# A change to a kernel

A Trainium2 kernel in raw Bass. Each change is traced through the code before it is run; then its result is given, and at the end why.

## The inputs

From the reference program:

~~~python
kernel_name = 'mk_adj_ffn_d1_adj_r2_46e2ec'
~~~

The reference program's inputs, by name, type and shape:

~~~text
x: float32 [64, 128, 128]
adj: float32 [128, 128]
L0_gnn_W1: float32 [128, 256]
L0_gnn_W2: float32 [256, 512]
L0_gnn_W3: float32 [512, 128]
L0_ffn_gate_w: float32 [128, 8]
L0_ffn_gate_b: float32 [8]
L0_ffn_w1: float32 [8, 128, 512]
L0_ffn_b1: float32 [8, 512]
L0_ffn_w2: float32 [8, 512, 128]
L0_ffn_b2: float32 [8, 128]
~~~

## The kernel

This version passes the check below. Parts that the changes do not touch are left out, as marked.

~~~python
from contextlib import ExitStack
import concourse.bass as bass
from concourse import mybir
P = 128
ALU = mybir.AluOpType
ACT = mybir.ActivationFunctionType
F32 = mybir.dt.float32
F32R = mybir.dt.float32r
BF16 = mybir.dt.bfloat16
U32 = mybir.dt.uint32
AX_X = mybir.AxisListType.X
LN_EPS = 1e-5
INF_TO = 10000.0
CAPACITY_FACTOR = 1.25
ROW_MEAN, ROW_RSTD, ROW_PROB, ROW_TOKEN, ROW = P, P + 1, P + 2, P + 3, P + 4
def uses(g):
    return g // 2 + 1
def adj_gnn_moe_kernel(nc, x, adj, gnn_w1, gnn_w2, gnn_w3, gate_w, gate_b, w1, b1, w2, b2, out):
    B, N, D = x.shape
    H1, H2 = gnn_w1.shape[1], gnn_w2.shape[1]
    E, _, F = w1.shape
    T = B * N
    CAP = -(-int(CAPACITY_FACTOR * T) // E)
    assert N == P and D == P and gnn_w3.shape[1] == P and float(int(CAPACITY_FACTOR * T)) == CAPACITY_FACTOR * T
    GB = 4
    NG = B // GB
    W = GB * P
    J1, J2 = H1 // P, H2 // P
    FC = F // P
    NT = CAP // P
    HEAD = 2
    BACK = 2
    BLOCKS = [[(e, 0, HEAD), (e + 1, 0, HEAD)] for e in range(0, E, 2)]
    BLOCKS += [[(e, t, 4)] for e in range(E) for t in range(HEAD, NT, 4)]
    e_end, t_end, _ = BLOCKS.pop()[0]
    BLOCKS += [[(e_end, t_end, 2)], [(e_end, t_end + 2, 2)]]
    NB = len(BLOCKS)
    HEADS = E // 2
    TILES = [sum(nt for _, _, nt in pieces) for pieces in BLOCKS]
    RING = 6
    YR = 6
    CLEARS = 4
    NO_TOKEN = float(2 * T)
    DROP = float(1 << 20)
    assert W == 512 and NG % 2 == 0 and NG >= 12 and J2 == 4 and E % 2 == 0 and 4 <= E <= NG - 6 and (NT - HEAD) % 4 == 0 and BACK * W <= CAP - HEAD * P and CAP % P == 0 and E * CAP % (CLEARS * P * GB) == 0 and J1 == 2 and FC == 4 and HEADS <= RING - 2 and NB >= HEADS + 6
    slots = nc.dram_tensor("slots", (E * CAP, ROW), F32, kind="Internal").ap()
# ... lines 47 to 49 left out
    with ctx:
        def sb(name, shape, dt=F32):
            return ctx.enter_context(nc.sbuf_tensor(name, shape, dt))
        def sem(name):
            return ctx.enter_context(nc.semaphore(name))
        ident = sb("ident", [P, P])
        adj_sb = sb("adj_sb", [P, P])
        adj_sq = sb("adj_sq", [P, P])
        at_f = sb("at_f", [P, P])
        at_h = sb("at_h", [P, P], F32R)
        at_l = sb("at_l", [P, P], F32R)
        gw1 = sb("gw1", [P, H1])
        gw1_h = sb("gw1_h", [P, H1], F32R)
        gw1_l = sb("gw1_l", [P, H1], F32R)
        gw2 = sb("gw2", [P, J1, H2])
        gw2_h = sb("gw2_h", [P, J1, H2], F32R)
# ... lines 66 to 71 left out
        before = sb("before", [P, P], BF16)
# ... lines 73 to 77 left out
        b1_in = sb("b1_in", [E * FC, P])
# ... lines 79 to 82 left out
        mv1 = sb("mv1", [P, GB, 2])
        ve1 = sb("ve1", [P, GB])
        rstd1 = sb("rstd1", [P, GB])
        xn = sb("xn", [P, GB, D])
        ax_h = sb("ax_h", [P, W], F32R)
        ax_l = sb("ax_l", [P, W], F32R)
        h1 = sb("h1", [P, GB, H1])
        ah_h = sb("ah_h", [P, J1, W], F32R)
# ... lines 91 to 117 left out
        w1_l = sb("w1_l", [P, E, F], F32R)
        w2_sb = sb("w2_sb", [P, E, FC, P])
        b2_sb = sb("b2_sb", [P, E, P])
        taken = [sb(f"taken{i}", [P, 4, ROW]) for i in range(RING)]
        xe = sb("xe", [P, 4, D])
        xe_h = sb("xe_h", [P, W], F32R)
        xe_l = sb("xe_l", [P, W], F32R)
        hid = sb("hid", [P, FC, W])
        y_bias = [sb(f"y_bias{i}", [P, 4, D]) for i in range(2)]
        y = [sb(f"y{i}", [P, 4, D]) for i in range(YR)]
# ... lines 128 to 131 left out
        banks = [ctx.enter_context(nc.psum_tensor(f"bank{i}", [P, W], F32)) for i in range(8)]
        ps_a, ps_b, ps_d, ps_e, ps_f, ps_s = banks[0], banks[1:3], banks[3:5], banks[5], banks[6], banks[7]
        ps_logit = ps_s[:, 0:GB * E].rearrange("p (g e) -> p g e", g=GB)
        ps_count = ps_s[:, GB * E:2 * GB * E].rearrange("p (g e) -> p g e", g=GB)
        ps_base = ps_s[:, 2 * GB * E:2 * GB * E + E]
        ps_t, ps_h, ps_y = ps_a, banks[1:5], banks[5:7]
        adj_in, gw1_in, gw2_in, gw3_in, small_in = sem("adj_in"), sem("gw1_in"), sem("gw2_in"), sem("gw3_in"), sem("small_in")
        x_in = [sem(f"x_in{i}") for i in range(2)]
        row_in = [sem(f"row_in{i}") for i in range(2)]
        w1_come = [sem(f"w1_come{i}") for i in range(2)]
        w2_come = sem("w2_come")
        taken_in = [sem(f"taken_in{i}") for i in range(RING)]
        slots_clear, x1_out = sem("slots_clear"), [sem(f"x1_out{i}") for i in range(2)]
        scattered = [sem(f"scattered{i}") for i in range(2)]
        res_out = [sem(f"res_out{i}") for i in range(YR)]
        consts, no_row_set, sq_done, at_done, at_split = sem("consts"), sem("no_row_set"), sem("sq_done"), sem("at_done"), sem("at_split")
        w_high, w_low, b1_done, b1_set = sem("w_high"), sem("w_low"), sem("b1_done"), sem("b1_set")
        ve1_set, rstd1_set, xn_set = sem("ve1_set"), sem("rstd1_set"), sem("xn_set")
        a_done, ax_h_set, ax_l_set = sem("a_done"), sem("ax_h_set"), sem("ax_l_set")
        b_done, h1_set = sem("b_done"), sem("h1_set")
        c_done, ah_h_set, ah_l_set = sem("c_done"), sem("ah_h_set"), sem("ah_l_set")
        d_done, h2_h_set, h2_l_set = sem("d_done"), sem("h2_h_set"), sem("h2_l_set")
        e_done, u_t_set, u_done, u_h_set, u_l_set = sem("e_done"), sem("u_t_set"), sem("u_done"), sem("u_h_set"), sem("u_l_set")
        f_done, x1_set = sem("f_done"), sem("x1_set")
        ve2_set, rstd2_set, xn2_set = sem("ve2_set"), sem("rstd2_set"), sem("xn2_set")
        t_done, xn2_t_set, logit_done = sem("t_done"), sem("xn2_t_set"), sem("logit_done")
        below_set, expo_set, prob_set = sem("below_set"), sem("expo_set"), sem("prob_set")
        chosen_set, count_done, slot_set = sem("chosen_set"), sem("count_done"), sem("slot_set")
        room_set = sem("room_set")
        ln1_link, ln2_link, route_link, slot_link = sem("ln1_link"), sem("ln2_link"), sem("route_link"), sem("slot_link")
        w1_h_set, w1_l_set = sem("w1_h_set"), sem("w1_l_set")
        shift_set, xe_set, xt_done, xe_h_set, xe_l_set = sem("shift_set"), sem("xe_set"), sem("xt_done"), sem("xe_h_set"), sem("xe_l_set")
        hid_done, hid_set = sem("hid_done"), sem("hid_set")
        y_done, y_read, y_set, res_set = sem("y_done"), sem("y_read"), sem("y_set"), sem("res_set")
        y_cut_set, y_inf_set, y_fixed = sem("y_cut_set"), sem("y_inf_set"), sem("y_fixed")
        block = ctx.enter_context(nc.Block())
        def pieces_before(n):
            return sum(len(p) for p in BLOCKS[:n])
        def loads_of(n):
            return 16 * sum(len(BLOCKS[m]) for m in range(n % RING, n + 1, RING))
        def results_before(n):
            return 16 * sum(TILES[m] for m in range(n % YR, n, YR))
        def halves(n):
            return range(TILES[n] // 2)
        def halves_before(n):
            return sum(len(halves(m)) for m in range(n))
        def y_place(n, h):
            at = halves_before(n) + h
            if n < 2:
                return ps_y[n], 2 * h * P
            return (ps_s, *ps_y)[(at - halves_before(2)) % 3], 0
        def spans(n):
            at = 0
            for e, t0, nt in BLOCKS[n]:
                yield e, t0, at, nt
                at += nt
        @block.sync
        def _(sp):
            def load_x(g):
                src = x_rows[g * W:(g + 1) * W, :].rearrange("(b n) d -> n b d", b=GB)
                sp.dma_start(xin[g % 2][:, :, :], src).then_inc(x_in[g % 2], 16)
            def load_row(g):
                src = x_rows[g * W:(g + 1) * W, :].rearrange("(b n) d -> n b d", b=GB)
                sp.dma_start(row[g % 2][:, :, 0:D], src).then_inc(row_in[g % 2], 16)
            def load_weights(e):
                if e >= 2:
                    sp.wait_ge(w1_l_set, e - 1)
                sp.dma_start(w1_in[e % 2][:, :], w1[e:e + 1, :, :].rearrange("e d f -> d (e f)")
                             ).then_inc(w1_come[e % 2], 16)
                sp.dma_start(w2_sb[:, e, :, :], w2[e:e + 1, :, :].rearrange("e (c p) d -> p (e c) d", p=P)
                             ).then_inc(w2_come, 16)
            load_x(0)
            sp.dma_start(adj_sb[:, :], adj).then_inc(adj_in, 16)
            sp.dma_start(gw1[:, :], gnn_w1).then_inc(gw1_in, 16)
            load_x(1)
            sp.dma_start(gw2[:, :, :], gnn_w2.rearrange("(j p) h -> p j h", p=P)).then_inc(gw2_in, 16)
            sp.dma_start(gw3[:, :, :], gnn_w3.rearrange("(j p) h -> p j h", p=P)).then_inc(gw3_in, 16)
            load_row(0)
            sp.dma_start(gate_sb[:, :], gate_w).then_inc(small_in, 16)
            sp.dma_start(gate_bb[:, :], gate_b.partition_broadcast(P)).then_inc(small_in, 16)
            sp.dma_start(b1_in[:, :], b1.rearrange("e (c p) -> (e c) p", p=P)).then_inc(small_in, 16)
            def clear_slots(part, parts):
                rows = E * CAP // parts
                dst = slots[part * rows:(part + 1) * rows, :]
                sp.dma_start(dst.rearrange("(p n g) c -> p n (g c)", p=P, g=GB),
                             no_row[:, :, :].rearrange("p g c -> p (g c)").unsqueeze(1)
                             .to_broadcast([P, rows // (P * GB), GB * ROW])).then_inc(slots_clear, 16)
            sp.wait_ge(xn_set, GB)
            load_x(2)
            sp.wait_ge(no_row_set, 2)
            clear_slots(0, CLEARS)
            sp.wait_ge(xn_set, 2 * GB)
            load_x(3)
            for part in range(1, CLEARS):
                clear_slots(part, CLEARS)
            def load_taken(n):
                for e, t0, at, nt in spans(n):
                    src = slots[e * CAP + t0 * P:e * CAP + (t0 + nt) * P, :].rearrange("(t p) c -> p t c", p=P)
                    sp.dma_start(taken[n % RING][:, at:at + nt, :], src).then_inc(taken_in[n % RING], 16)
# ... lines 231 to 260 left out
        def _(pool):
            nc.gpsimd.memset(ident[:, :], 0.0).then_inc(consts, 1)
            pool.wait_ge(consts, 1)
            nc.gpsimd.affine_select(out=ident[:, :], in_=ident[:, :], compare_op=ALU.not_equal, fill=1.0,
# ... lines 265 to 267 left out
            def power1(g):
                pool.wait_ge(ve1_set, g + 1)
                nc.gpsimd.tensor_tensor(rstd1[:, :], ve1[:, :], minus_half[:, :], ALU.pow).then_inc(rstd1_set, 1)
# ... lines 271 to 279 left out
            nc.gpsimd.iota(rank[:, :], pattern=[[-1, E]], base=E, channel_multiplier=0,
                           allow_small_or_imprecise_dtypes=True).then_inc(consts, 1)
            nc.gpsimd.iota(first_slot[:, :], pattern=[[CAP, E]], base=0, channel_multiplier=0,
                           allow_small_or_imprecise_dtypes=True).then_inc(consts, 1)
            nc.gpsimd.iota(token_no[:, :], pattern=[[P, GB]], base=0, channel_multiplier=1,
                           allow_small_or_imprecise_dtypes=True).then_inc(consts, 1)
            nc.gpsimd.memset(chosen[0][:, GB, :], 0.0).then_inc(consts, 1)
            def scatter(g):
                pool.wait_ge(slots_clear, 16 * CLEARS)
                pool.wait_ge(x1_out[g % 2], 16 * uses(g))
                pool.wait_ge(slot_set, g + 1)
                for j in range(GB):
                    nc.gpsimd.indirect_dma_start(
                        out=slots, out_offset=bass.IndirectOffsetOnAxis(slot_no[g % 2][:, j:j + 1], 0),
                        in_=row[g % 2][:, j, :], in_offset=None,
                        bounds_check=E * CAP - 1, oob_is_err=False).then_inc(scattered[g % 2], 16)
            def power2(g):
                pool.wait_ge(ve2_set, g + 1)
                nc.gpsimd.tensor_tensor(row[g % 2][:, :, ROW_RSTD], ve2[:, :], minus_half[:, :], ALU.pow
                                        ).then_inc(rstd2_set, 1)
            def heads_loaded():
                for n in range(HEADS):
                    pool.wait_ge(taken_in[n % RING], loads_of(n))
            def step(i):
                if i > 0:
                    power2(i - 1)
                if i + 3 < NG:
                    power1(i + 3)
                if i in (8, 12):
                    nc.gpsimd.drain()
                if 0 < i < NG - 1:
                    scatter(i - 1)
# ... lines 312 to 318 left out
            def results(n):
                if n == 0:
                    pool.wait_ge(x1_out[0], 16 * NG // 2)
                    pool.wait_ge(x1_out[1], 16 * NG // 2)
                for h in halves(n):
                    pool.wait_ge(res_set, halves_before(n) + h + 1)
                    for t in range(2 * h, 2 * h + 2):
                        nc.gpsimd.indirect_dma_start(
                            out=out_rows, out_offset=bass.IndirectOffsetOnAxis(res_row[n % YR][:, t:t + 1], 0),
                            in_=y[n % YR][:, t, :], in_offset=None,
                            bounds_check=T - 1, oob_is_err=False).then_inc(res_out[n % YR], 16)
            for n in range(NB):
                results(n)
                if n in (7, 14):
                    nc.gpsimd.drain()
            for i in range(YR):
                pool.wait_ge(res_out[i], results_before(NB - 1 - (NB - 1 - i) % YR) + 16 * TILES[NB - 1 - (NB - 1 - i) % YR])
        @block.scalar
        def _(act):
            def high(dst, src, done):
                nc.scalar.activation(dst, src, ACT.Copy).then_inc(done, 1)
            def load_x(g):
                act.wait_ge(xn_set, GB * g - GB)
                src = x_rows[g * W:(g + 1) * W, :].rearrange("(b n) d -> n b d", b=GB)
                act.dma_start(xin[g % 2][:, :, :], src).then_inc(x_in[g % 2], 16)
            act.wait_ge(gw1_in, 16)
            high(gw1_h[:, :], gw1[:, :], w_high)
            act.wait_ge(at_done, 1)
            high(at_f[:, :], ps_f[:, 0:P], at_split)
            high(at_h[:, :], ps_f[:, 0:P], at_split)
            def layer_a(g):
                act.wait_ge(a_done, g + 1)
                high(ax_h[:, :], ps_a[:, :], ax_h_set)
            def layer_b(g, halves=range(2)):
                for k in halves:
                    act.wait_ge(b_done, 2 * g + k + 1)
                    nc.scalar.activation(h1[:, 2 * k:2 * k + 2, :].rearrange("p g h -> p (g h)"), ps_b[k][:, :],
                                         ACT.Relu).then_inc(h1_set, 1)
            def layer_c(g, chunks=range(J1)):
                for j in chunks:
                    act.wait_ge(c_done, J1 * g + j + 1)
                    high(ah_h[:, j, :], ps_b[j][:, :], ah_h_set)
            def layer_d(g, k):
                act.wait_ge(d_done, J2 * g + k + 1)
                nc.scalar.activation(h2_h[:, k, :], ps_d[k % 2][:, :], ACT.Relu).then_inc(h2_h_set, 1)
            def layer_e(g):
                act.wait_ge(e_done, g + 1)
                nc.scalar.copy(u_t[:, :], ps_e[:, :]).then_inc(u_t_set, 1)
            def layer_e_turned(g):
                act.wait_ge(u_done, g + 1)
                high(u_h[:, :], ps_e[:, :], u_h_set)
            def gate_t(g):
                act.wait_ge(t_done, g + 1)
                high(xn2_t[:, :], ps_a[:, :], xn2_t_set)
            def gate_exp(g):
                act.wait_ge(below_set, g + 1)
                nc.scalar.activation(expo[:, :, :], below[:, :, :], ACT.Exp).then_inc(expo_set, 1)
            layer_a(0)
            act.wait_ge(gw2_in, 16)
            for j in range(J1):
                high(gw2_h[:, j, :], gw2[:, j, :], w_high)
            layer_b(0)
            layer_c(0)
            layer_a(1)
            act.wait_ge(gw3_in, 16)
            high(gw3_h[:, :, :], gw3[:, :, :], w_high)
            def w1_high(e):
                act.wait_ge(w1_come[e % 2], 16 * uses(e))
                high(w1_h[:, e, :], w1_in[e % 2][:, :], w1_h_set)
            def xe_high(n):
                act.wait_ge(xt_done, n + 1)
                c = TILES[n] * P
                high(xe_h[:, 0:c], ps_t[:, 0:c], xe_h_set)
            def norm(n):
                r = taken[n % RING]
                act.wait_ge(shift_set, n - HEADS)
                act.wait_ge(xt_done, n)
                for t in range(TILES[n]):
                    op = nc.scalar.activation(xe[:, t, :], r[:, t, 0:D], ACT.Identity,
                                              bias=r[:, t, ROW_MEAN:ROW_MEAN + 1], scale=r[:, t, ROW_RSTD:ROW_RSTD + 1])
                op.then_inc(xe_set, 1)
            def times_prob(n, t):
                if t % 2 == 0:
                    act.wait_ge(y_read, halves_before(n) + t // 2 + 1)
                op = nc.scalar.activation(y[n % YR][:, t, :], y_bias[n % 2][:, t, :], ACT.Copy,
                                          scale=taken[n % RING][:, t, ROW_PROB:ROW_PROB + 1])
                if t % 2:
                    op.then_inc(y_set, 1)
            def hidden(n, piece, scaled=()):
                e, _, at, nt = list(spans(n))[piece]
                cols = slice(at * P, (at + nt) * P)
                for k in range(FC):
                    act.wait_ge(hid_done, FC * (pieces_before(n) + piece) + k + 1)
                    nc.scalar.activation(hid[:, k, cols], ps_h[k][:, cols], ACT.Relu,
                                         bias=b1_t[:, e * FC + k:e * FC + k + 1]).then_inc(hid_set, 1)
                    if k < len(scaled):
                        times_prob(n - 1, scaled[k])
            def step(i):
                first, last = i == 0, i == NG - 1
                if not first and i + 3 < NG:
                    load_x(i + 3)
                layer_d(i, 0)
                layer_d(i, 1)
                if not first and not last:
                    layer_a(i + 1)
                layer_d(i, 2)
                layer_d(i, 3)
                if not last:
                    layer_b(i + 1, range(1))
                if not first:
                    gate_t(i - 1)
                if not last:
                    layer_b(i + 1, range(1, 2))
                if last:
                    xe_high(0)
                if not first:
                    gate_exp(i - 1)
                layer_e(i)
                if not last:
                    layer_c(i + 1, range(J1 - 1))
                if last:
                    act.wait_ge(b1_set, 1)
                    hidden(0, 0)
                layer_e_turned(i)
                if not last:
                    layer_c(i + 1, range(J1 - 1, J1))
                if 2 <= i < 2 + E:
                    w1_high(i - 2)
# ... lines 447 to 457 left out
            for n in range(2, NB):
                late = range(0 if n == 3 else TILES[n - 1] - 2, TILES[n - 1])
                for piece in range(len(BLOCKS[n])):
                    hidden(n, piece, late if n > 2 and piece == 0 else ())
                if n + 1 < NB:
                    xe_high(n + 1)
# ... lines 464 to 474 left out
        def _(dve):
            v = nc.vector
            def low(dst, full, high, done):
                v.tensor_tensor(dst, full, high.bitcast(F32), ALU.subtract).then_inc(done, 1)
            def chain(sem_, base):
                n = [0]
                def link(op):
                    n[0] += 1
                    op.then_inc(sem_, 1)
                    dve.wait_ge(sem_, base(n[0]))
                return link
            def ln1_sums(g):
                dve.wait_ge(x_in[g % 2], 16 * uses(g))
                for j in range(GB):
                    op = v.bn_stats(stat1[:, j, :], xin[g % 2][:, j, :])
                op.then_inc(ln1_link, 1)
                dve.wait_ge(ln1_link, 2 * g + 1)
            def ln1_stats(g):
                for j in range(GB):
                    op = v.bn_aggr(mv1[:, j, :], stat1[:, j, :])
                op.then_inc(ln1_link, 1)
                dve.wait_ge(ln1_link, 2 * g + 2)
                v.tensor_scalar(ve1[:, :], mv1[:, :, 1], LN_EPS, None, ALU.add).then_inc(ve1_set, 1)
            def ln1_apply(g):
                if g > 0:
                    dve.wait_ge(a_done, g)
                dve.wait_ge(rstd1_set, g + 1)
                for j in range(GB):
                    v.tensor_scalar(xn[:, j, :], xin[g % 2][:, j, :], mv1[:, j, 0:1], rstd1[:, j:j + 1],
                                    ALU.subtract, ALU.mult).then_inc(xn_set, 1)
            ln1_sums(0)
            ln1_stats(0)
            dve.wait_ge(adj_in, 16)
            v.tensor_tensor(adj_sq[:, :], adj_sb[:, :], adj_sb[:, :], ALU.mult).then_inc(sq_done, 1)
            dve.wait_ge(gw1_in, 16)
            dve.wait_ge(w_high, 1)
            low(gw1_l[:, :], gw1[:, :], gw1_h[:, :], w_low)
            ln1_apply(0)
            dve.wait_ge(at_split, 2)
            low(at_l[:, :], at_f[:, :], at_h[:, :], at_split)
            ln1_sums(1)
            def layer_a(g):
                dve.wait_ge(ax_h_set, g + 1)
                low(ax_l[:, :], ps_a[:, :], ax_h[:, :], ax_l_set)
            def layer_d(g, k):
                dve.wait_ge(h2_h_set, J2 * g + k + 1)
                v.scalar_tensor_tensor(h2_l[:, k, :], ps_d[k % 2][:, :], 0.0, h2_h[:, k, :].bitcast(F32),
                                       ALU.max, ALU.subtract).then_inc(h2_l_set, 1)
            def layer_c(g, chunks=range(J1)):
                for j in chunks:
                    dve.wait_ge(ah_h_set, J1 * g + j + 1)
                    low(ah_l[:, j, :], ps_b[j][:, :], ah_h[:, j, :], ah_l_set)
            def layer_e(g):
                dve.wait_ge(u_h_set, g + 1)
                low(u_l[:, :], ps_e[:, :], u_h[:, :], u_l_set)
            def w1_low(e):
                dve.wait_ge(w1_h_set, e + 1)
                low(w1_l[:, e, :], w1_in[e % 2][:, :], w1_h[:, e, :], w1_l_set)
            def residual(g):
                r = row[g % 2]
                dve.wait_ge(row_in[g % 2], 16 * uses(g))
                dve.wait_ge(f_done, g + 1)
                op = v.tensor_tensor(r[:, :, 0:D], r[:, :, 0:D], ps_f[:, :].rearrange("p (g d) -> p g d", g=GB), ALU.add)
                op.then_inc(x1_set, 1)
                dve.wait_ge(x1_set, g + 1)
                for j in range(GB):
                    op = v.bn_stats(stat2[:, j, :], r[:, j, 0:D])
                op.then_inc(ln2_link, 1)
            def residual_stats(g):
                r = row[g % 2]
                dve.wait_ge(ln2_link, 3 * g + 1)
                v.tensor_copy(r[:, :, ROW_TOKEN], token_no[:, :])
                for j in range(GB):
                    op = v.bn_aggr(r[:, j, ROW_MEAN:ROW_MEAN + 2], stat2[:, j, :])
                op.then_inc(ln2_link, 1)
                dve.wait_ge(ln2_link, 3 * g + 2)
                v.tensor_scalar(ve2[:, :], r[:, :, ROW_RSTD], LN_EPS, None, ALU.add).then_inc(ve2_set, 1)
                v.tensor_scalar(token_no[:, :], token_no[:, :], float(W), None, ALU.add).then_inc(ln2_link, 1)
            def ln2_apply(g):
                r = row[g % 2]
                dve.wait_ge(rstd2_set, g + 1)
                for j in range(GB):
                    v.tensor_scalar(xn2[:, j, :], r[:, j, 0:D], r[:, j, ROW_MEAN:ROW_MEAN + 1],
                                    r[:, j, ROW_RSTD:ROW_RSTD + 1], ALU.subtract, ALU.mult).then_inc(xn2_set, 1)
            def over_experts(a):
                return a.unsqueeze(2).to_broadcast([P, GB, E])
            def over_graphs(a):
                return a.unsqueeze(1).to_broadcast([P, GB, E])
            def route(g):
# ... lines 564 to 580 left out
                if g + 1 < NG:
                    count = c[:, 0:GB, :] if first_back else c[:, :, :]
                    with nc.allow_low_precision("counts up to B are exact in bfloat16"):
                        link(v.tensor_reduce(nxt[:, GB, :], count.rearrange("p g e -> p e g"), AX_X, ALU.add))
# ... lines 585 to 587 left out
            def slot_of(g):
                link = chain(slot_link, lambda n: 3 * g + n)
                dve.wait_ge(count_done, g + 1)
                v.tensor_scalar(over[:, :, :], ps_count, float(CAP), DROP, ALU.is_ge, ALU.mult)
                link(v.tensor_tensor(slot_all[:, :, :], ps_count, over_graphs(first_slot[:, :]), ALU.add))
                link(v.tensor_tensor(slot_any[:, :, :], slot_all[:, :, :], over[:, :, :], ALU.add))
                link(v.tensor_tensor(slot_hot[:, :, :], slot_any[:, :, :], chosen[g % 2][:, 0:GB, :], ALU.mult))
                with nc.allow_low_precision("slot numbers are integers under 2 ** 24"):
                    v.tensor_reduce(slot_no[g % 2][:, :], slot_hot[:, :, :], AX_X, ALU.add).then_inc(slot_set, 1)
            def slot_from_back(g):
                link = chain(slot_link, lambda n: 3 * g + n)
                dve.wait_ge(room_set, 1)
                dve.wait_ge(count_done, g + 1)
                v.tensor_tensor(over[:, :, :], ps_count, over_graphs(room[:, :]), ALU.is_ge)
                link(v.scalar_tensor_tensor(slot_all[:, :, :], over_graphs(first_slot[:, :]), float(CAP - 1), ps_count,
                                            ALU.add, ALU.subtract))
                link(v.scalar_tensor_tensor(slot_any[:, :, :], over[:, :, :], DROP, slot_all[:, :, :],
                                            ALU.mult, ALU.add))
                link(v.tensor_tensor(slot_hot[:, :, :], slot_any[:, :, :], chosen[g % 2][:, 0:GB, :], ALU.mult))
                with nc.allow_low_precision("slot numbers are integers under 2 ** 24"):
                    v.tensor_reduce(slot_no[g % 2][:, :], slot_hot[:, :, :], AX_X, ALU.add).then_inc(slot_set, 1)
            layer_a(0)
            ln1_stats(1)
            dve.wait_ge(gw2_in, 16)
            for j in range(J1):
                dve.wait_ge(w_high, 2 + j)
                low(gw2_l[:, j, :], gw2[:, j, :], gw2_h[:, j, :], w_low)
            ln1_apply(1)
            layer_c(0)
            layer_a(1)
            def rest_of_start():
                dve.wait_ge(gw3_in, 16)
                dve.wait_ge(w_high, 2 + J1)
                low(gw3_l[:, :, :], gw3[:, :, :], gw3_h[:, :, :], w_low)
                dve.wait_ge(b1_done, 1)
                v.tensor_copy(b1_t[:, :], ps_s[:, 0:E * FC]).then_inc(b1_set, 1)
                ln1_sums(2)
                ln1_stats(2)
                dve.wait_ge(consts, 9)
                dve.wait_ge(small_in, 48)
            def norm(n):
                r = taken[n % RING]
                dve.wait_ge(taken_in[n % RING], loads_of(n))
                if n > 0:
                    dve.wait_ge(xt_done, n)
                for t in range(TILES[n]):
                    op = v.tensor_scalar(xe[:, t, :], r[:, t, 0:D], r[:, t, ROW_MEAN:ROW_MEAN + 1],
                                         r[:, t, ROW_RSTD:ROW_RSTD + 1], ALU.subtract, ALU.mult)
                op.then_inc(xe_set, 1)
            def xe_low(n):
                c = TILES[n] * P
                dve.wait_ge(xe_h_set, n + 1)
                low(xe_l[:, 0:c], ps_t[:, 0:c], xe_h[:, 0:c], xe_l_set)
            def shift(n):
                r = taken[n % RING]
                dve.wait_ge(taken_in[n % RING], loads_of(n))
                t = slice(0, TILES[n])
                v.scalar_tensor_tensor(r[:, t, ROW_MEAN], r[:, t, ROW_MEAN], -1.0, r[:, t, ROW_RSTD],
                                       ALU.mult, ALU.mult).then_inc(shift_set, 1)
            def add_bias(n, h):
                if n == 0 and h == 0:
                    dve.wait_ge(w2_come, 16 * (E + 1))
                if n >= YR and h == 0:
                    dve.wait_ge(res_out[n % YR], results_before(n))
                dve.wait_ge(y_done, halves_before(n) + (h + 1 if n > 1 else len(halves(n))))
                e, = [e for e, _, at, nt in spans(n) if at <= 2 * h < at + nt]
                bank, col = y_place(n, h)
                ps = bank[:, col:col + 2 * P].rearrange("p (t d) -> p t d", t=2)
                bias = b2_sb[:, e, :].unsqueeze(1).to_broadcast([P, 2, D])
                v.tensor_tensor(y_bias[n % 2][:, 2 * h:2 * h + 2, :], ps, bias, ALU.add).then_inc(y_read, 1)
            def finish(n, h, between=None):
                at = halves_before(n) + h + 1
                r, yy, t = taken[n % RING], y[n % YR], slice(2 * h, 2 * h + 2)
                dve.wait_ge(y_set, at)
                v.tensor_scalar(y_cut[:, t, :], yy[:, t, :], -INF_TO, INF_TO, ALU.max, ALU.min).then_inc(y_cut_set, 1)
# ... lines 663 to 673 left out
            def step(i):
                first, last = i == 0, i == NG - 1
                if not first:
                    residual(i - 1)
                layer_d(i, 0)
                if not first:
                    residual_stats(i - 1)
                layer_d(i, 1)
                if first:
                    rest_of_start()
                if not first and not last:
                    layer_a(i + 1)
                if not first:
                    ln2_apply(i - 1)
                layer_d(i, 2)
                if first:
                    layer_d(i, 3)
                if i + 2 < NG:
                    ln1_apply(i + 2)
                if i + 3 < NG:
                    ln1_sums(i + 3)
                if not first:
                    layer_d(i, 3)
                if i + 3 < NG:
                    ln1_stats(i + 3)
                if last:
                    norm(0)
                    xe_low(0)
                if not first:
                    route(i - 1)
                if not first and not last:
                    slot_of(i - 1)
                if 3 <= i < 3 + E:
                    w1_low(i - 3)
                if not last:
                    layer_c(i + 1, range(J1 - 1))
                if last:
                    norm(1)
                layer_e(i)
                if not last:
                    layer_c(i + 1, range(J1 - 1, J1))
            for i in range(NG):
                step(i)
# ... lines 717 to 732 left out
            for n in range(2, NB):
                if n == 2:
                    xe_low(n + 1)
                for h in halves(n - 1):
                    finish(n - 1, h, (lambda: xe_low(n + 1)) if n == NB - 2 and h == 1 else None)
                    if n == 2 and h == 0:
                        for half in halves(n):
                            add_bias(n, half)
                if HEADS < n + 2 < NB:
                    shift(n + 2)
# ... lines 743 to 749 left out
            for h in halves(NB - 1):
                finish(NB - 1, h)
        @block.tensor
        def _(pe):
            mm = nc.tensor.matmul
            def split(ps, stat_h, stat_l, mov_h, mov_l, start, stop, low_wait=None):
                mm(ps, stat_h, mov_h, start=start, stop=False)
                mm(ps, stat_l, mov_h, start=False, stop=False)
                if low_wait:
                    low_wait()
                return mm(ps, stat_h, mov_l, start=False, stop=stop)
            def keep_clock(ps, n):
                for _ in range(n):
                    mm(ps[:, 0:P], ident[:, :], ident[:, :], start=True, stop=True)
            pe.wait_ge(consts, 2)
            keep_clock(ps_e, 8)
            pe.wait_ge(sq_done, 1)
            nc.tensor.transpose(ps_f[:, 0:P], adj_sq[:, :], ident[:, :]).then_inc(at_done, 1)
            keep_clock(ps_e, 4)
            pe.wait_ge(at_split, 1)
            def layer_a(g):
                if g > 0:
                    pe.wait_ge(xn_set, GB * g + GB)
                for j in range(GB):
                    if g == 0:
                        pe.wait_ge(xn_set, j + 1)
                    op = mm(ps_a[:, j * P:(j + 1) * P], xn[:, j, :], at_f[:, :], start=True, stop=True)
                op.then_inc(a_done, 1)
            def layer_b(g, graphs=range(GB)):
                if 0 in graphs:
                    pe.wait_ge(ax_h_set, g + 1)
                    pe.wait_ge(ax_l_set, g + 1)
                for j in graphs:
                    dst = ps_b[j // 2][:, (j % 2) * H1:(j % 2 + 1) * H1]
                    cols = slice(j * P, (j + 1) * P)
                    mm(dst, ax_h[:, cols], gw1_h[:, :], start=True, stop=False)
                    mm(dst, ax_h[:, cols], gw1_l[:, :], start=False, stop=False)
                    op = mm(dst, ax_l[:, cols], gw1_h[:, :], start=False, stop=True)
                    if j % 2:
                        op.then_inc(b_done, 1)
            def layer_c(g, chunks=range(J1)):
                if 0 in chunks and g > 0:
                    pe.wait_ge(h1_set, 2 * g + 2)
                for c in chunks:
                    for j in range(GB):
                        if g == 0 and c == 0 and j % 2 == 0:
                            pe.wait_ge(h1_set, j // 2 + 1)
                        op = mm(ps_b[c][:, j * P:(j + 1) * P], h1[:, j, c * P:(c + 1) * P], at_f[:, :],
                                start=True, stop=True)
                    op.then_inc(c_done, 1)
            def layer_d(g, k, halves=range(J1)):
                if k >= 2:
                    pe.wait_ge(h2_l_set, J2 * g + k - 1)
                for c in halves:
                    if k == 0:
                        pe.wait_ge(ah_h_set, J1 * g + c + 1)
                    cols = slice(k * P, (k + 1) * P)
                    lw = (lambda: pe.wait_ge(ah_l_set, J1 * g + c + 1)) if k == 0 else None
                    op = split(ps_d[k % 2][:, :], gw2_h[:, c, cols], gw2_l[:, c, cols], ah_h[:, c, :], ah_l[:, c, :],
                               c == 0, c == J1 - 1, lw)
                if J1 - 1 in halves:
                    op.then_inc(d_done, 1)
            def layer_e(g, chunks):
                if g == 0 and 0 in chunks:
                    pe.wait_ge(w_high, 2 + J1)
                    pe.wait_ge(w_low, 2 + J1)
                for k in chunks:
                    pe.wait_ge(h2_l_set, J2 * g + k + 1)
                    op = split(ps_e[:, :], gw3_h[:, k, :], gw3_l[:, k, :], h2_h[:, k, :], h2_l[:, k, :],
                               k == 0, k == J2 - 1)
                if J2 - 1 in chunks:
                    op.then_inc(e_done, 1)
            def layer_e_turned(g):
                pe.wait_ge(u_t_set, g + 1)
                for j in range(GB):
                    op = nc.tensor.transpose(ps_e[:, j * P:(j + 1) * P], u_t[:, j * P:(j + 1) * P], ident[:, :])
                op.then_inc(u_done, 1)
            def layer_f(g):
                if g > 0:
                    pe.wait_ge(x1_set, g)
                pe.wait_ge(u_h_set, g + 1)
                split(ps_f[:, :], at_h[:, :], at_l[:, :], u_h[:, :], u_l[:, :], True, True,
                      lambda: pe.wait_ge(u_l_set, g + 1)).then_inc(f_done, 1)
            def gate_t(g, last=False):
                if not last:
                    pe.wait_ge(xn2_set, GB * g + GB)
                    pe.wait_ge(ax_h_set, g + 3)
                    pe.wait_ge(ax_l_set, g + 3)
                for j in range(GB):
                    if last:
                        pe.wait_ge(xn2_set, GB * g + j + 1)
                    op = nc.tensor.transpose(ps_a[:, j * P:(j + 1) * P], xn2[:, j, :], ident[:, :])
                op.then_inc(t_done, 1)
            def gate_logits(g):
                pe.wait_ge(xn2_t_set, g + 1)
                if g == 0:
                    pe.wait_ge(b1_set, 1)
                    pe.wait_ge(consts, 9)
                if g > 0:
                    pe.wait_ge(slot_set, g)
                if g == NG - BACK:
                    mm(ps_base, ones[:, :], chosen[g % 2][:, GB, :], start=True, stop=True)
                for j in range(GB):
                    op = mm(ps_logit[:, j, :], xn2_t[:, j * P:(j + 1) * P], gate_sb[:, :], start=True, stop=True)
                op.then_inc(logit_done, 1)
            def gate_counts(g):
                first_back = g == NG - BACK
                c = chosen[g % 2]
                flat = ps_s[:, GB * E:2 * GB * E]
                pe.wait_ge(chosen_set, g + 1)
                mm(flat, before[:, :], c[:, 0:GB, :].rearrange("p g e -> p (g e)"), start=True, stop=False)
                for d in range(1, GB):
                    op = mm(flat[:, d * E:], ones[:, :], c[:, 0:GB - d, :].rearrange("p g e -> p (g e)"),
                            start=False, stop=first_back and d == GB - 1)
                if not first_back:
                    op = mm(ps_count, ones[:, :], c[:, GB, :].unsqueeze(1).to_broadcast([P, GB, E]),
                            start=False, stop=True)
                op.then_inc(count_done, 1)
            def transposes(n):
                pe.wait_ge(xe_set, n + 1)
                for t in range(TILES[n]):
                    op = nc.tensor.transpose(ps_t[:, t * P:(t + 1) * P], xe[:, t, :], ident[:, :])
                op.then_inc(xt_done, 1)
            def hidden(n, piece):
                e, _, at, nt = list(spans(n))[piece]
                c = slice(at * P, (at + nt) * P)
                if n < HEADS:
                    pe.wait_ge(w1_h_set, e + 1)
                    pe.wait_ge(w1_l_set, e + 1)
                pe.wait_ge(xe_h_set, n + 1)
                for k in range(FC):
                    cols = slice(k * P, (k + 1) * P)
                    if piece > 0:
                        pe.wait_ge(hid_set, FC * (pieces_before(n) + piece - 1) + k + 1)
                    split(ps_h[k][:, c], w1_h[:, e, cols], w1_l[:, e, cols], xe_h[:, c], xe_l[:, c], True, True,
                          (lambda: pe.wait_ge(xe_l_set, n + 1)) if k == 0 else None).then_inc(hid_done, 1)
            def experts_out(n, half):
                at = halves_before(n) + half - halves_before(2)
                if at == 0:
                    pe.wait_ge(slot_set, NG)
                if at > 0:
                    pe.wait_ge(y_read, halves_before(at) if at < 3 else at + halves_before(2) - 2)
                bank, col = y_place(n, half)
                if n == 0 and half == 0:
                    pe.wait_ge(w2_come, 16 * (E + 1))
                piece, e = [(i, e) for i, (e, _, at, nt) in enumerate(spans(n)) if at <= 2 * half < at + nt][0]
                for k in range(FC):
                    pe.wait_ge(hid_set, FC * (pieces_before(n) + piece) + k + 1)
                    for t in range(2 * half, 2 * half + 2):
                        dst = bank[:, col + (t - 2 * half) * P:col + (t - 2 * half + 1) * P]
                        op = mm(dst, hid[:, k, t * P:(t + 1) * P],
                                w2_sb[:, e, k, :], start=k == 0 and t == 2 * half and col == 0,
                                stop=k == FC - 1 and t == 2 * half + 1 and (n > 1 or half == 1))
                op.then_inc(y_done, 1)
            layer_a(0)
            keep_clock(ps_e, 4)
            pe.wait_ge(w_high, 1)
            pe.wait_ge(w_low, 1)
            layer_b(0)
            keep_clock(ps_e, 3)
            layer_c(0)
            layer_a(1)
            pe.wait_ge(small_in, 48)
            nc.tensor.transpose(ps_s[:, 0:E * FC], b1_in[:, :], ident[0:E * FC, 0:E * FC]).then_inc(b1_done, 1)
            pe.wait_ge(w_low, 1 + J1)
            pe.wait_ge(w_high, 1 + J1)
            pe.wait_ge(at_split, 3)
            def step(i):
                first, last = i == 0, i == NG - 1
                layer_d(i, 0, range(1))
                if not first:
                    layer_f(i - 1)
                layer_d(i, 0, range(1, J1))
                layer_d(i, 1)
                if not first and not last:
                    layer_a(i + 1)
                layer_d(i, 2)
                layer_d(i, 3)
                if last:
                    layer_e(i, range(1))
                    gate_t(i - 1, last)
                    layer_e(i, range(1, 3))
                    pe.wait_ge(xn2_t_set, i)
                    transposes(0)
                    gate_logits(i - 1)
                    layer_e(i, range(3, J2))
                    hidden(0, 0)
                    layer_e_turned(i)
                    gate_counts(i - 1)
                else:
                    layer_b(i + 1, range(GB // 2))
                    if not first:
                        gate_t(i - 1)
                    layer_b(i + 1, range(GB // 2, GB))
                    layer_e(i, range(1))
                    if not first:
                        gate_logits(i - 1)
                    layer_e(i, range(1, J2))
                    if not first:
                        gate_counts(i - 1)
                    layer_c(i + 1, range(J1 - 1))
                    layer_e_turned(i)
                    layer_c(i + 1, range(J1 - 1, J1))
            for i in range(NG):
                step(i)
# ... lines 955 to 960 left out
            hidden(1, 0)
            gate_t(end, True)
            hidden(1, 1)
            gate_logits(end)
# ... lines 965 to 968 left out
            for n in range(2, NB):
                for piece in range(len(BLOCKS[n])):
                    hidden(n, piece)
                if n + 1 == HEADS:
                    experts_out(n, 0)
                    transposes(n + 1)
                    experts_out(n, 1)
                else:
                    if n + 1 < NB:
                        transposes(n + 1)
                    for half in halves(n):
                        experts_out(n, half)
_INS = ['x', 'adj', 'L0_gnn_W1', 'L0_gnn_W2', 'L0_gnn_W3', 'L0_ffn_gate_w', 'L0_ffn_gate_b', 'L0_ffn_w1', 'L0_ffn_b1',
        'L0_ffn_w2', 'L0_ffn_b2']
def kernel(**inputs):
# ... lines 984 to 989 left out
    for name in _INS:
        a = _np.ascontiguousarray(inputs[name])
        arrays[f"in_{name}"] = a
        args.append(nc.dram_tensor(f"in_{name}", a.shape, _mybir.dt.from_np(a.dtype), kind="ExternalInput").ap())
    out = nc.dram_tensor("out", inputs["x"].shape, _mybir.dt.float32, kind="ExternalOutput").ap()
# ... lines 995 to 998 left out
~~~

## The check

Each version is built for the chip and then run in the instruction-level simulator with its race detector on. The run must end, and the outputs must be finite and agree with the reference within bounds. A version can fail by a data race, a semaphore race, a deadlock, NaN or inf, wrong values, a read of memory that it has not written, or a refusal by the build. The simulator fills memory that was never written with NaN and refuses most reads of bytes that still belong to an earlier tile.

## Change 1, to the kernel above

~~~diff
--- before.py
+++ after.py
@@ -148,6 +148,7 @@
         w_high, w_low, b1_done, b1_set = sem("w_high"), sem("w_low"), sem("b1_done"), sem("b1_set")
         ve1_set, rstd1_set, xn_set = sem("ve1_set"), sem("rstd1_set"), sem("xn_set")
         a_done, ax_h_set, ax_l_set = sem("a_done"), sem("ax_h_set"), sem("ax_l_set")
+        a_half_done, ax_half_h_set, ax_half_l_set = sem("a_half_done"), sem("ax_half_h_set"), sem("ax_half_l_set")
         b_done, h1_set = sem("b_done"), sem("h1_set")
         c_done, ah_h_set, ah_l_set = sem("c_done"), sem("ah_h_set"), sem("ah_l_set")
         d_done, h2_h_set, h2_l_set = sem("d_done"), sem("h2_h_set"), sem("h2_l_set")
@@ -164,6 +165,9 @@
         hid_done, hid_set = sem("hid_done"), sem("hid_set")
         y_done, y_read, y_set, res_set = sem("y_done"), sem("y_read"), sem("y_set"), sem("res_set")
         y_cut_set, y_inf_set, y_fixed = sem("y_cut_set"), sem("y_inf_set"), sem("y_fixed")
+        HALF = W // 2
+        first_a = [(slice(0, HALF), ps_a, a_half_done, ax_half_h_set, ax_half_l_set),
+                   (slice(HALF, W), ps_d[0], a_done, ax_h_set, ax_l_set)]
         block = ctx.enter_context(nc.Block())
         def pieces_before(n):
             return sum(len(p) for p in BLOCKS[:n])
@@ -341,11 +345,11 @@
                 act.wait_ge(xn_set, GB * g - GB)
                 src = x_rows[g * W:(g + 1) * W, :].rearrange("(b n) d -> n b d", b=GB)
                 act.dma_start(xin[g % 2][:, :, :], src).then_inc(x_in[g % 2], 16)
-            act.wait_ge(gw1_in, 16)
-            high(gw1_h[:, :], gw1[:, :], w_high)
             act.wait_ge(at_done, 1)
             high(at_f[:, :], ps_f[:, 0:P], at_split)
             high(at_h[:, :], ps_f[:, 0:P], at_split)
+            act.wait_ge(gw1_in, 16)
+            high(gw1_h[:, :], gw1[:, :], w_high)
             def layer_a(g):
                 act.wait_ge(a_done, g + 1)
                 high(ax_h[:, :], ps_a[:, :], ax_h_set)
@@ -373,11 +377,13 @@
             def gate_exp(g):
                 act.wait_ge(below_set, g + 1)
                 nc.scalar.activation(expo[:, :, :], below[:, :, :], ACT.Exp).then_inc(expo_set, 1)
-            layer_a(0)
+            for cols, bank, done, high_set, _ in first_a:
+                act.wait_ge(done, 1)
+                high(ax_h[:, cols], bank[:, cols], high_set)
             act.wait_ge(gw2_in, 16)
-            for j in range(J1):
-                high(gw2_h[:, j, :], gw2[:, j, :], w_high)
+            high(gw2_h[:, 0, :], gw2[:, 0, :], w_high)
             layer_b(0)
+            high(gw2_h[:, 1, :], gw2[:, 1, :], w_high)
             layer_c(0)
             layer_a(1)
             act.wait_ge(gw3_in, 16)
@@ -506,13 +512,13 @@
             ln1_stats(0)
             dve.wait_ge(adj_in, 16)
             v.tensor_tensor(adj_sq[:, :], adj_sb[:, :], adj_sb[:, :], ALU.mult).then_inc(sq_done, 1)
+            ln1_sums(1)
+            ln1_apply(0)
+            dve.wait_ge(xn_set, GB)
+            ln1_stats(1)
             dve.wait_ge(gw1_in, 16)
             dve.wait_ge(w_high, 1)
             low(gw1_l[:, :], gw1[:, :], gw1_h[:, :], w_low)
-            ln1_apply(0)
-            dve.wait_ge(at_split, 2)
-            low(at_l[:, :], at_f[:, :], at_h[:, :], at_split)
-            ln1_sums(1)
             def layer_a(g):
                 dve.wait_ge(ax_h_set, g + 1)
                 low(ax_l[:, :], ps_a[:, :], ax_h[:, :], ax_l_set)
@@ -606,16 +612,19 @@
                 link(v.tensor_tensor(slot_hot[:, :, :], slot_any[:, :, :], chosen[g % 2][:, 0:GB, :], ALU.mult))
                 with nc.allow_low_precision("slot numbers are integers under 2 ** 24"):
                     v.tensor_reduce(slot_no[g % 2][:, :], slot_hot[:, :, :], AX_X, ALU.add).then_inc(slot_set, 1)
-            layer_a(0)
-            ln1_stats(1)
+            for cols, bank, _, high_set, low_set in first_a:
+                dve.wait_ge(high_set, 1)
+                low(ax_l[:, cols], bank[:, cols], ax_h[:, cols], low_set)
+            ln1_apply(1)
             dve.wait_ge(gw2_in, 16)
             for j in range(J1):
                 dve.wait_ge(w_high, 2 + j)
                 low(gw2_l[:, j, :], gw2[:, j, :], gw2_h[:, j, :], w_low)
-            ln1_apply(1)
-            layer_c(0)
+                layer_c(0, range(j, j + 1))
             layer_a(1)
             def rest_of_start():
+                dve.wait_ge(at_split, 2)
+                low(at_l[:, :], at_f[:, :], at_h[:, :], at_split)
                 dve.wait_ge(gw3_in, 16)
                 dve.wait_ge(w_high, 2 + J1)
                 low(gw3_l[:, :, :], gw3[:, :, :], gw3_h[:, :, :], w_low)
@@ -771,12 +780,20 @@
                 if g > 0:
                     pe.wait_ge(xn_set, GB * g + GB)
                 for j in range(GB):
-                    if g == 0:
-                        pe.wait_ge(xn_set, j + 1)
                     op = mm(ps_a[:, j * P:(j + 1) * P], xn[:, j, :], at_f[:, :], start=True, stop=True)
                 op.then_inc(a_done, 1)
+            def layer_a_first():
+                for half, (_, bank, done, _, _) in enumerate(first_a):
+                    for j in range(2 * half, 2 * half + 2):
+                        pe.wait_ge(xn_set, j + 1)
+                        op = mm(bank[:, j * P:(j + 1) * P], xn[:, j, :], at_f[:, :], start=True, stop=True)
+                    op.then_inc(done, 1)
             def layer_b(g, graphs=range(GB)):
-                if 0 in graphs:
+                if g == 0:
+                    _, _, _, high_set, low_set = first_a[graphs[0] // 2]
+                    pe.wait_ge(high_set, 1)
+                    pe.wait_ge(low_set, 1)
+                elif 0 in graphs:
                     pe.wait_ge(ax_h_set, g + 1)
                     pe.wait_ge(ax_l_set, g + 1)
                 for j in graphs:
@@ -801,6 +818,9 @@
                 if k >= 2:
                     pe.wait_ge(h2_l_set, J2 * g + k - 1)
                 for c in halves:
+                    if g == 0 and k == 0:
+                        pe.wait_ge(w_high, 2 + c)
+                        pe.wait_ge(w_low, 2 + c)
                     if k == 0:
                         pe.wait_ge(ah_h_set, J1 * g + c + 1)
                     cols = slice(k * P, (k + 1) * P)
@@ -827,6 +847,8 @@
             def layer_f(g):
                 if g > 0:
                     pe.wait_ge(x1_set, g)
+                else:
+                    pe.wait_ge(at_split, 3)
                 pe.wait_ge(u_h_set, g + 1)
                 split(ps_f[:, :], at_h[:, :], at_l[:, :], u_h[:, :], u_l[:, :], True, True,
                       lambda: pe.wait_ge(u_l_set, g + 1)).then_inc(f_done, 1)
@@ -901,19 +923,15 @@
                                 w2_sb[:, e, k, :], start=k == 0 and t == 2 * half and col == 0,
                                 stop=k == FC - 1 and t == 2 * half + 1 and (n > 1 or half == 1))
                 op.then_inc(y_done, 1)
-            layer_a(0)
-            keep_clock(ps_e, 4)
+            layer_a_first()
+            keep_clock(ps_e, 2)
             pe.wait_ge(w_high, 1)
             pe.wait_ge(w_low, 1)
-            layer_b(0)
-            keep_clock(ps_e, 3)
+            layer_b(0, range(GB // 2))
+            layer_b(0, range(GB // 2, GB))
+            keep_clock(ps_e, 1)
             layer_c(0)
             layer_a(1)
-            pe.wait_ge(small_in, 48)
-            nc.tensor.transpose(ps_s[:, 0:E * FC], b1_in[:, :], ident[0:E * FC, 0:E * FC]).then_inc(b1_done, 1)
-            pe.wait_ge(w_low, 1 + J1)
-            pe.wait_ge(w_high, 1 + J1)
-            pe.wait_ge(at_split, 3)
             def step(i):
                 first, last = i == 0, i == NG - 1
                 layer_d(i, 0, range(1))
@@ -921,6 +939,9 @@
                     layer_f(i - 1)
                 layer_d(i, 0, range(1, J1))
                 layer_d(i, 1)
+                if first:
+                    pe.wait_ge(small_in, 48)
+                    nc.tensor.transpose(ps_s[:, 0:E * FC], b1_in[:, :], ident[0:E * FC, 0:E * FC]).then_inc(b1_done, 1)
                 if not first and not last:
                     layer_a(i + 1)
                 layer_d(i, 2)
~~~

### Trace

1. Hunks in order.
- Three new semaphores: a_half_done, ax_half_h_set, ax_half_l_set.
- `first_a`: columns 0:256 in ps_a (bank 0), 256:512 in ps_d[0] (bank 3), with their semaphores.
- ScalarE: at_f and at_h now precede gw1_h. The first ax_h is made in two halves. gw2_h[1] moves after layer_b(0).
- VectorE: ln1_sums(1), ln1_apply(0), a wait on xn_set, and ln1_stats(1) now precede gw1_l. at_l moves into rest_of_start. ax_l is made in halves. ln1_apply(1) moves up, and layer_c(0) interleaves with gw2_l.
- TensorE: layer_a_first; layer_b(0) in halves; w_high/w_low waits in layer_d(0,0); the at_split wait in layer_f(0); the b1 transpose moves into step 0.

2. New names. `HALF`, `first_a` and the semaphores stand in the outer scope after `ps_d` and `ps_a` exist. The loop variables `cols, bank, done, high_set, _` are local to each engine function. The nested functions that use `cols` or `bank` (hidden, add_bias and layer_b among them) assign their own, and `high` and `low` are not rebound. The printed list holds roughly a hundred semaphores, so three more stay below the 256 on the core, of which some are reserved.

3. Counts of a_done, ax_h_set, ax_l_set. layer_a_first increments a_half_done after graphs 0 and 1 and a_done once after graphs 2 and 3. ScalarE raises ax_half_h_set to 1 and ax_h_set to 1; VectorE does the same for the low halves. layer_a(1) then brings a_done to 2, and `act.wait_ge(a_done, g + 1)` with g=1 asks for 2. gate_t's `g + 3` therefore still matches.

4. Is a bank touched by two engines at once in the split? TensorE writes bank 0 (graphs 0, 1), then bank 3, while ScalarE reads bank 0 after a_half_done. These are different banks. VectorE reads bank 0 after ax_half_h_set, when ScalarE has moved on to bank 3. VectorE reads bank 3 only after ax_h_set. keep_clock writes bank 5. The Trainium skill's PSUM page makes any two engines in one bank and quadrant a collision, and here each pair is separated by a wait or by bank.

5. Reuse of those banks. layer_a(1) rewrites bank 0. Before it, layer_b(0, range(0,2)) picks `first_a[0]` and waits for ax_half_h_set and ax_half_l_set, so both readers have finished. layer_d(0,0) rewrites bank 3, and layer_b(0, range(2,4)) picks `first_a[1]` and waits ax_h_set and ax_l_set at 1. Both reuses are covered.

6. layer_b(0) operands. gw1_h and gw1_l: `pe.wait_ge(w_high, 1)` and `w_low, 1` remain ahead of it. Graphs 0 and 1 read ax columns 0:256, the first half; graphs 2 and 3 read 256:512, the second. b_done reaches 1 and 2 at j=1 and j=3, as ScalarE's layer_b(0) expects. Later calls have g of at least 1 and take the `elif 0 in graphs` arm.

7. Does ln1_stats(1) overwrite mv1 under ln1_apply(0)? The added `dve.wait_ge(xn_set, GB)` waits for all four increments of ln1_apply(0), so mv1 and rstd1 have been read. stat1: ln1_sums(1) rewrites it after stats(0) waited ln1_link 2. ln1_link values run 1 (sums 0), 2 (stats 0), 3 (sums 1), 4 (stats 1), matching `2 * g + 1` and `2 * g + 2`.

8. ve1 and rstd1 against GpSimd. stats(1) writes ve1 after ln1_apply(0) waited rstd1_set 1, so power1(0) has read ve1. power1(1) writes rstd1 only after ve1_set 2, which follows the xn_set wait. Some calling lines of power1 are left out, but its own waits decide this.

9. xn reuse. ln1_apply(1) overwrites xn after `dve.wait_ge(a_done, g)` with g=1, that is a_done 1, raised by the last of the four matmuls. The skill's TensorE page has matmuls completing in program order, so graphs 0 and 1 are covered too. VectorE has also waited on both high halves. mv1 at stats(2): layer_a(1) on VectorE waits ax_h_set 2, which implies a_done 2 and xn_set 8, so ln1_apply(1) has finished.

10. Removed TensorE waits: small_in 48, w_low 3, w_high 3, at_split 3.
- gw2 chunk 0 is the second increment of each weight semaphore and chunk 1 the third. layer_d(0,0) waits `2 + c`, so 2 for c=0 and 3 for c=1. layer_d(0,1) to (0,3) come later in the queue.
- at_h and at_l are used only in layer_f, where `pe.wait_ge(at_split, 3)` now stands for g=0. The same wait protects ps_f, since at_f and at_h read it before at_l's increment.
- small_in moved together with the b1 transpose.

11. at_l in rest_of_start: `dve.wait_ge(at_split, 2)` covers both at_f and at_h. TensorE's early uses need only at_f, covered by at_split 1 before layer_a_first.

12. Interleaved layer_c(0) on VectorE. For j=0 it waits w_high 2, writes gw2_l[0], then waits ah_h_set 1. ScalarE reaches that after gw2_h[0], both h1 halves, gw2_h[1] and c_done 1. None of these needs VectorE work beyond ax_l and gw1_l, already issued. For j=1 it waits w_high 3 and ah_h_set 2. ps_b is rewritten by layer_b(1) only after layer_d(0,0) waited ah_l_set 1 and 2.

13. Deadlock at the start? ScalarE now first waits at_done, which needs sq_done, which VectorE issues after adj_in and ln1_stats(0), with no ScalarE dependency. gw1_h then follows. ln1_sums(1) needs load_x(1), which the sync queue issues with no wait in front. There is no cycle.

14. Deadlock around step 0? VectorE's rest_of_start waits b1_done. TensorE issues that transpose after layer_d(0,1), and before layer_d(0,2), which waits h2_l_set 1. VectorE supplies h2_l_set 1 and 2 before rest_of_start, and w_high 4 comes from ScalarE before its step 0. layer_e(0) waits w_low 4, written inside rest_of_start. layer_f(0) in step 1 waits at_split 3, also from there. The order resolves.

15. ps_s after the move: the transpose writes bank 7, VectorE copies after b1_done, and gate_logits(0) in step 1 waits b1_set 1. No other access to it falls in step 0.

16. Weighing. Every moved read has its producer's wait, and the arithmetic is unchanged. The riskiest new access is the use of ps_d[0] for half of the first layer A, closed by layer_b(0)'s waits on ax_h_set and ax_l_set before layer_d(0,0). Next is the early ln1_stats(1), closed by `dve.wait_ge(xn_set, GB)`. The forecast is that the version passes.

Verdict before the run: it passes the check (chance of passing: 92 in 100).

### Result

The version passed the check.

## Why change 1 passed

A near version failed with a data race:

~~~text
RaceCondition: Single-core race (core 0)
WRITE(mv1) without proper synchronization with prior op READ(mv1) which is DVE instruction #15, but this WRITE is only synchronized with DVE instructions through #14.
Prior Instruction I-1767 : DVE TensorScalarPtr wait:S[rstd1_set]>=1 out=[dt.float32@xn_set:[[512, 128], [1, 128]]] in=[dt.float32@xin0_set:[[512, 128], [1, 128]], dt.float32@mv1_set:[[8, 128], [1, 1]], dt.float32@rstd1_set:[[4, 128], [1, 1]]] op0=AluOpType.subtract reverse0=False op1=AluOpType.mult reverse1=False apply_transpose=False is_tensor_scalar_addr=False is_scalar_tensor_tensor=False is_tensor_tensor_scan=False negate_second_output=False  update:S[xn_set]++1
[cut]
~~~

From that version to this one:

~~~diff
--- before.py
+++ after.py
@@ -515,4 +515,5 @@
             ln1_sums(1)
             ln1_apply(0)
+            dve.wait_ge(xn_set, GB)
             ln1_stats(1)
             dve.wait_ge(gw1_in, 16)
~~~

The easiest place to break is the early `ln1_stats(1)`. It rewrites `mv1`, which the four `tensor_scalar` operations of `ln1_apply(0)` read as `mv1[:, j, 0:1]`.

In the passing kernel `ln1_stats(1)` stood after `layer_a(0)`. There `dve.wait_ge(ax_h_set, g + 1)` implied `a_done` 1, hence `xn_set` 4. The change moves it ahead of that wait. `dve.wait_ge(xn_set, GB)` now does the ordering: each of the four readers increments `xn_set` once, so the value 4 means that all have completed.

The near version lacks only that line. Its message names a READ of `mv1` by a TensorScalarPtr that updates `xn_set`, DVE instruction #15, and a WRITE synchronized only through #14. Counting from 1: four `bn_stats`, four `bn_aggr`, the `ve1` add, the `adj_sq` product and the four `bn_stats` of `ln1_sums(1)` make 14, covered by the `ln1_link` 3 wait. So #15 is the read for j=0, and the unnamed writer is likely the first `bn_aggr` of `ln1_stats(1)`.

The deciding rule comes from the message: program order on the Vector queue does not order this write after the read; a semaphore wait or an explicit drain must. Whether the near version would harm a chip run is not run.

The trace in hindsight. The forecast was right. Step 7 decided it: it names `mv1`, the readers in `ln1_apply(0)` and the added `xn_set` wait, and its `ln1_link` values 1 to 4 recount correctly. Step 16 ranks this access second, behind `ps_d[0]`; the near run shows that it is a real race once the line is gone.

Other recounts hold: `w_high` and `w_low` reach 2 and 3 for the `gw2` chunks and 4 for `gw3`; `xn_set` is 8 after `ln1_apply(1)`; the printed semaphores number 92, or 95 with the new ones. One clause of step 6 is too wide: later `layer_b` calls on graphs 2 and 3 skip the `elif 0 in graphs` arm, as they did before the change, and rely on the waits of the call on graphs 0 and 1 ahead of them. Step 8 noted that some callers of `power1` are left out and rested on its own waits.

The result settles the bank reuse, `at_l` and start-order doubts for the simulator only.

To carry over. When a Vector-engine stage that rewrites a shared buffer is moved earlier, list the waits it used to follow, and check that one still covers the completion of every earlier reader on that same engine, since the race detector does not accept queue order for that.
